# A change to a kernel

A Trainium2 kernel in Tile for eight cores. Each change is traced through the code before it is run; then its result is given, and at the end why.

## The reference

~~~python
import numpy as np
import jax
import jax.numpy as jnp
def _softmax(x, axis=-1):
    return jax.nn.softmax(x, axis=axis)
def _gelu(x):
    return jax.nn.gelu(x, approximate=True)
def _silu(x):
    return jax.nn.silu(x)
def _sigmoid(x):
    return jax.nn.sigmoid(x)
def _layernorm(x, axis=-1, eps=1e-05):
    m = jnp.mean(x, axis=axis, keepdims=True)
    v = jnp.var(x, axis=axis, keepdims=True)
    return (x - m) / jnp.sqrt(v + eps)
def _scatter_add(tgt, idx, src, axis=0):
    return tgt.at[idx].add(src)
def _segment_sum(src, seg, n):
    return jax.ops.segment_sum(src, seg, n)
kernel_name = 'mk_macaron_d1_jaxref_r4_429858'
def setup_float32(seed: int=0):
    np.random.seed(seed)
    _w = jnp.asarray
    def _L0_attn_setup():
        import jax, jax.numpy as jnp
        import numpy as np
        def _sin_rpe(Lq, d_model, dtype):
            inv_freq = 1.0 / 10000.0 ** (jnp.arange(0, d_model, 2, dtype=jnp.float32) / d_model)
            pos = jnp.arange(-(Lq - 1), Lq, dtype=jnp.float32)
            ang = pos[:, None] * inv_freq[None, :]
            emb = jnp.zeros((2 * Lq - 1, d_model), dtype=jnp.float32)
            emb = emb.at[:, 0::2].set(jnp.sin(ang)).at[:, 1::2].set(jnp.cos(ang))
            return emb.astype(dtype)
        def _rel_shift(x):
            B, H, Lq, Lr = x.shape
            xp = jnp.concatenate([jnp.zeros((B, H, Lq, 1), x.dtype), x], axis=-1)
            xp = xp.reshape(B, H, Lr + 1, Lq)
            return xp[:, :, 1:].reshape(B, H, Lq, Lr)[..., Lr - Lq:]
        key = jax.random.key(0)
        ks = jax.random.split(key, 7)
        B, Lq, D, H = (1, 512, 256, 16)
        d_head = D // H
        s = 0.02
        return {'w': jax.random.normal(ks[0], (B, Lq, D), jnp.float32), 'Wq': jax.random.normal(ks[1], (D, D), jnp.float32) * s, 'Wk': jax.random.normal(ks[2], (D, D), jnp.float32) * s, 'Wv': jax.random.normal(ks[3], (D, D), jnp.float32) * s, 'Wr': jax.random.normal(ks[4], (D, D), jnp.float32) * s, 'u_bias': jax.random.normal(ks[5], (H, d_head), jnp.float32) * 0.02, 'v_bias': jax.random.normal(ks[6], (H, d_head), jnp.float32) * 0.02}
    _L0_attn_in = _L0_attn_setup()
    def _L0_ffn_setup():
        import jax, jax.numpy as jnp
        import numpy as np
        TOP_K = 2
        key = jax.random.key(0)
        k1, k2, k3, k4 = jax.random.split(key, 4)
        B_, S, D = (4, 2048, 256)
        E, R = (8, 16)
        x = jax.random.normal(k1, (B_, S, D), dtype=jnp.float32)
        Wg = jax.random.normal(k2, (D, E), dtype=jnp.float32) * 0.02
        A = jax.random.normal(k3, (E, D, R), dtype=jnp.float32) * 0.02
        Bm = jax.random.normal(k4, (E, R, D), dtype=jnp.float32) * 0.02
        return {'x': x, 'Wg': Wg, 'A': A, 'B': Bm}
    _L0_ffn_in = _L0_ffn_setup()
    _d = {'L0_attn_w': _L0_attn_in['w'], 'L0_attn_Wq': _L0_attn_in['Wq'], 'L0_attn_Wk': _L0_attn_in['Wk'], 'L0_attn_Wv': _L0_attn_in['Wv'], 'L0_attn_Wr': _L0_attn_in['Wr'], 'L0_attn_u_bias': _L0_attn_in['u_bias'], 'L0_attn_v_bias': _L0_attn_in['v_bias'], 'L0_ffn_Wg': _L0_ffn_in['Wg'], 'L0_ffn_A': _L0_ffn_in['A'], 'L0_ffn_B': _L0_ffn_in['B']}
    _x0 = _d['L0_attn_w']
    _d['L0_attn_w'] = jax.random.normal(jax.random.fold_in(jax.random.key(0), 1), (2, 2048, 256), dtype=_x0.dtype)
    del _x0
    return _d
def reference_float32(L0_attn_w, L0_attn_Wq, L0_attn_Wk, L0_attn_Wv, L0_attn_Wr, L0_attn_u_bias, L0_attn_v_bias, L0_ffn_Wg, L0_ffn_A, L0_ffn_B):
    def _L0_attn_ref(w, Wq, Wk, Wv, Wr, u_bias, v_bias):
        import jax, jax.numpy as jnp
        import numpy as np
        def _sin_rpe(Lq, d_model, dtype):
            inv_freq = 1.0 / 10000.0 ** (jnp.arange(0, d_model, 2, dtype=jnp.float32) / d_model)
            pos = jnp.arange(-(Lq - 1), Lq, dtype=jnp.float32)
            ang = pos[:, None] * inv_freq[None, :]
            emb = jnp.zeros((2 * Lq - 1, d_model), dtype=jnp.float32)
            emb = emb.at[:, 0::2].set(jnp.sin(ang)).at[:, 1::2].set(jnp.cos(ang))
            return emb.astype(dtype)
        def _rel_shift(x):
            B, H, Lq, Lr = x.shape
            xp = jnp.concatenate([jnp.zeros((B, H, Lq, 1), x.dtype), x], axis=-1)
            xp = xp.reshape(B, H, Lr + 1, Lq)
            return xp[:, :, 1:].reshape(B, H, Lq, Lr)[..., Lr - Lq:]
        B, Lq, D = w.shape
        H, d_head = u_bias.shape
        scale = 1.0 / np.sqrt(d_head).astype(np.float32)
        r = _sin_rpe(Lq, D, w.dtype)
        q = (w @ Wq.T).reshape(B, Lq, H, d_head).transpose(0, 2, 1, 3)
        k = (w @ Wk.T).reshape(B, Lq, H, d_head).transpose(0, 2, 1, 3)
        v = (w @ Wv.T).reshape(B, Lq, H, d_head).transpose(0, 2, 1, 3)
        rp = (r @ Wr.T).reshape(2 * Lq - 1, H, d_head).transpose(1, 0, 2)
        AC = jnp.einsum('bhid,bhjd->bhij', q + u_bias[None, :, None, :], k)
        BD = jnp.einsum('bhid,hjd->bhij', q + v_bias[None, :, None, :], rp)
        BD = _rel_shift(BD)
        attn = jax.nn.softmax((AC + BD) * scale, axis=-1)
        out = jnp.einsum('bhij,bhjd->bhid', attn, v)
        return out.transpose(0, 2, 1, 3).reshape(B, Lq, D)
    def _L0_ffn_ref(x, Wg, A, B):
        import jax, jax.numpy as jnp
        import numpy as np
        TOP_K = 2
        D = x.shape[-1]
        E = Wg.shape[-1]
        xs = x.reshape(-1, D)
        gate_logits = xs @ Wg
        topw, sel = jax.lax.top_k(gate_logits, TOP_K)
        topw = jax.nn.softmax(topw.astype(jnp.float32), axis=-1).astype(x.dtype)
        cw = jnp.sum(jax.nn.one_hot(sel, E, dtype=x.dtype) * topw[..., None], axis=1)
        h = jnp.einsum('td,edr->ter', xs, A)
        hw = h * cw[..., None]
        out = jnp.einsum('ter,erd->td', hw, B)
        return out.reshape(x.shape)
    x = L0_attn_w
    x = x + 0.5 * _L0_ffn_ref(_layernorm(x, axis=-1), L0_ffn_Wg, L0_ffn_A, L0_ffn_B)
    x = x + _L0_attn_ref(_layernorm(x, axis=-1), L0_attn_Wq, L0_attn_Wk, L0_attn_Wv, L0_attn_Wr, L0_attn_u_bias, L0_attn_v_bias)
    x = x + 0.5 * _L0_ffn_ref(_layernorm(x, axis=-1), L0_ffn_Wg, L0_ffn_A, L0_ffn_B)
    return x
_drawn_inputs = setup_float32
def setup_float32(seed=0):
    import zlib
    import numpy as np
    out = dict(_drawn_inputs(seed))
    spreads = {}
    factors = {'L0_attn_Wq': 8.0,
     'L0_attn_Wk': 8.0,
     'L0_attn_Wv': 7.583,
     'L0_attn_Wr': 8.0,
     'L0_attn_u_bias': 8.0,
     'L0_attn_v_bias': 8.0,
     'L0_ffn_Wg': 3.617,
     'L0_ffn_A': 3.114,
     'L0_ffn_B': 3.123}
    for name, (base, spread) in spreads.items():
        noise = np.random.default_rng([zlib.crc32(name.encode()), seed]).standard_normal(out[name].shape)
        drawn = base * np.exp(spread * noise) if base else spread * noise
        out[name] = jnp.asarray(drawn.astype(out[name].dtype))
    for name, factor in factors.items():
        out[name] = (out[name] * factor).astype(out[name].dtype)
    return out
def setup_inputs():
    return {k: jnp.asarray(v).astype(jnp.bfloat16) for k, v in setup_float32(0).items()}
def reference(**inputs):
    out = reference_float32(**{k: v.astype(jnp.float32) for k, v in inputs.items()})
    return jax.tree.map(lambda v: v.astype(jnp.bfloat16), out)
~~~

## The kernel

This version passes the check below.

~~~python
import numpy as np
import ml_dtypes
import concourse.bass as bass
from concourse import mybir
from concourse.kernels.custom_comms.mesh import tile_mesh_allgather_device, tile_mesh_alltoall_device
F32 = mybir.dt.float32
BF16 = mybir.dt.bfloat16
F16 = mybir.dt.float16
U8 = mybir.dt.uint8
AF = mybir.ActivationFunctionType
ALU = mybir.AluOpType
AX = mybir.AxisListType
PSUM = bass.MemoryType.PSUM
GROUPS = [list(range(8))]
L = 2048
D = 256
NF = 64
CH = 512
WIN = 1024
RANK = 111
SHIFT = 2.76
def input_shard_spec():
    eight = ("core_a", "core_b", "hbm")
    return {
        "L0_attn_Wq": (eight, None),
        "L0_attn_Wk": (eight, None),
        "L0_attn_Wv": (eight, None),
        "L0_attn_Wr": (eight, None),
        "L0_attn_u_bias": (eight, None),
        "L0_attn_v_bias": (eight, None),
    }
def _bf(a):
    return np.ascontiguousarray(a, dtype=np.float64).astype(np.float32).astype(ml_dtypes.bfloat16)
def _hf(a):
    return np.ascontiguousarray(a, dtype=np.float64).astype(np.float16)
def _tables():
    om = 1.0 / 10000.0 ** (np.arange(0, D, 2) / D)
    nh, ng, ext = 52, 12, 1.2
    step = 2 * np.pi / ((L + CH) * ext)
    nu = np.concatenate([om[:nh], (np.arange(ng) + 0.5) * step])
    def phi(y):
        return np.concatenate([np.sin(np.outer(y, nu)), np.cos(np.outer(y, nu))], 1)
    def emb(p):
        e = np.zeros((len(p), D))
        a = np.outer(p, om)
        e[:, 0::2] = np.sin(a)
        e[:, 1::2] = np.cos(a)
        return e
    dm = np.zeros((D, 8, 2 * NF))
    for ic in range(4):
        i0 = ic * CH
        for v in range(2):
            y = np.arange(-CH, i0 + CH + 1) if v == 0 else np.arange(i0 - CH, L)
            off = (L - 1 - i0) if v == 0 else (-i0 - 1 - L)
            p = phi(y)
            e = emb(y + off)
            lam = 1e-10 * len(y)
            dm[:, ic * 2 + v, :] = np.linalg.solve(p.T @ p + lam * np.eye(2 * NF), p.T @ e).T
    dm = dm.reshape(2, 128, 8, 128).transpose(1, 0, 2, 3)
    m = np.arange(WIN)
    ph = [phi(w * WIN + m) for w in range(2)]
    u, s, _ = np.linalg.svd(np.concatenate(ph, 1), full_matrices=False)
    u = u[:, :RANK] * np.sqrt(WIN)
    kb = np.zeros((128, 4, WIN))
    vt = np.zeros((128, 4, 2, 128))
    for g in range(4):
        rows = np.array([r for r in range(128) if not 32 * g <= r < 32 * g + 17])
        kb[rows, g, :] = u.T
        kb[32 * g + 16, g, :] = 1.0
        for w in range(2):
            vt[:, g, w, rows] = (u.T @ ph[w] / WIN).T
    l = np.arange(CH)
    tab = np.zeros((128, 2, CH))
    tab[:, 0] = np.concatenate([np.cos(np.outer(nu, l))] * 2, 0)
    tab[:, 1] = np.concatenate([np.sin(np.outer(nu, l))] * 2, 0)
    jj = np.arange(128)
    ident = np.eye(128)
    masks = np.zeros((128, 4, 128), np.uint8)
    masks[:] = (jj[:, None] >= jj[None, :])[:, None, :]
    rl = emb(np.array([-float(L)])).reshape(2, 128).T
    return _hf(dm), _hf(kb), _hf(vt), _hf(tab), _bf(ident), masks, _hf(rl)
class _Kernel:
    def __init__(self, tc, ins, out):
        self.tc, self.nc, self.ins, self.out = tc, tc.nc, ins, out
    def run(self):
        tc, nc = self.tc, self.nc
        from contextlib import ExitStack
        with ExitStack() as st:
            self.cp = st.enter_context(tc.tile_pool(name="const", bufs=1))
            self.wp = st.enter_context(tc.tile_pool(name="work", bufs=2))
            self.load()
            self.sa = st.enter_context(tc.tile_pool(name="sa", bufs=2, space=PSUM))
            self.mp = st.enter_context(tc.tile_pool(name="misc", bufs=4, space=PSUM))
            self.qa, self.dg, self.have = {}, {}, set()
            E = mybir.EngineType
            self.loaded, self.queue = False, []
            self.queries, self.keys = set(), set()
            with tc.manual_schedule(engines={E.PE}):
                for _ in self.ffn1(0):
                    pass
                self.weights()
                self.second = self.ffn1(1)
                for _ in range(5):
                    next(self.second)
                self.rest = self.qkv(0)
                while next(self.rest) != "ready":
                    pass
                for _ in self.prep(0, (0,)):
                    if len(self.keys) < 4:
                        next(self.rest)
            self.loaded = True
            self.ptp = st.enter_context(tc.tile_pool(name="pt", bufs=18))
            with tc.manual_schedule(engines={E.PE, E.Activation, E.DVE}):
                self.attention()
            self.guard()
    def misc(self, shape, dt=F32, name="m"):
        return self.mp.tile(shape, dt, name=name, tag="m")
    def load(self):
        nc, cp, ins = self.nc, self.cp, self.ins
        dm, kb, vt, tab, ident, masks, rl = _tables()
        def const(name, arr, dt, eng):
            d = nc.inline_tensor(arr, name=name)
            t = cp.tile(list(arr.shape), dt, name="c_" + name)
            eng.dma_start(out=t[:], in_=d[:])
            return t
        pid = nc.sync.partition_id()
        self.xb = cp.tile([128, 4, 256], BF16, name="xb")
        xv = ins["L0_attn_w"].flatten_outer_dims().rearrange("(t c p) d -> c p t d", t=4, c=8)
        nc.sync.dma_start(out=self.xb[:], in_=xv[bass.ds(pid, 1)].rearrange("c p t d -> (c p) t d"))
        self.ident = const("ident", ident, BF16, nc.scalar)
        self.idh = cp.tile([128, 128], F16, name="idh")
        nc.vector.tensor_copy(self.idh[:], self.ident[:])
        self.ga = cp.tile([128, 2, 136], BF16, name="ga")
        self.gah = cp.tile([128, 2, 136], F16, name="gah")
        self.bmh = cp.tile([128, 256], F16, name="bmh")
        nc.scalar.dma_start(out=self.ga[:, :, 0:8], in_=ins["L0_ffn_Wg"].rearrange("(h p) e -> p h e", p=128))
        for h in range(2):
            nc.scalar.dma_start(
                out=self.ga[:, h, 8:136].rearrange("p (e r) -> p e r", e=8),
                in_=ins["L0_ffn_A"][:, h * 128 : (h + 1) * 128, :].rearrange("e p r -> p e r"),
            )
        self.bm = cp.tile([128, 256], BF16, name="bm")
        nc.scalar.dma_start(out=self.bm[:], in_=ins["L0_ffn_B"].rearrange("e r d -> (e r) d"))
        nc.scalar.copy(self.gah[:], self.ga[:])
        nc.scalar.copy(self.bmh[:], self.bm[:])
        self.wst = cp.tile([128, 256], BF16, name="wst")
        for k, n in enumerate(("L0_attn_Wq", "L0_attn_Wk", "L0_attn_Wv", "L0_attn_Wr")):
            nc.sync.dma_start(out=self.wst[32 * k : 32 * k + 32, :], in_=ins[n])
        self.ub = cp.tile([128, 1], BF16, name="ub")
        self.vb = cp.tile([128, 1], BF16, name="vb")
        nc.gpsimd.memset(self.ub[:], 0.0)
        nc.gpsimd.memset(self.vb[:], 0.0)
        for g in range(4):
            for t, n in ((self.ub, "L0_attn_u_bias"), (self.vb, "L0_attn_v_bias")):
                nc.sync.dma_start(out=t[32 * g : 32 * g + 16, :], in_=ins[n][g % 2].unsqueeze(1))
        self.dm = const("dm", dm, F16, nc.sync)
        self.vt = const("vt", vt, F16, nc.sync)
        self.tab = const("tab", tab, F16, nc.sync)
        self.masks = const("masks", masks, U8, nc.sync)
        self.rl = const("rl", rl, F16, nc.scalar)
        self.rlm = cp.tile([128, 2], F16, name="rlm")
        self.sd = cp.tile([128, 2, 16, 2], F16, name="sd")
        self.vb32 = cp.tile([128, 1], F32, name="vb32")
        self.ub32 = cp.tile([128, 1], F32, name="ub32")
        self.vu32 = cp.tile([128, 1], F32, name="vu32")
        self.kaug = cp.tile([128, 4, L], F16, name="kaug")
        kbd = nc.inline_tensor(kb, name="kb")
        for g in range(4):
            for w in range(2):
                nc.sync.dma_start(out=self.kaug[:, g, w * WIN : (w + 1) * WIN], in_=kbd[:, g, :])
        self.half = cp.tile([128, 4], F32, name="half")
        nc.gpsimd.memset(self.half[:], -0.5)
        self.hmask = cp.tile([128, 2], F16, name="hmask")
        nc.gpsimd.memset(self.hmask[:], 0.0)
        self.blk = cp.tile([128, 128], BF16, name="blk")
        nc.gpsimd.memset(self.blk[:], 0.0)
        self.pick = cp.tile([128, 64], F16, name="pick")
        nc.gpsimd.memset(self.pick[:], 0.0)
        for g in range(4):
            r = slice(32 * g, 32 * g + 32)
            nc.gpsimd.memset(self.hmask[r, g % 2 : g % 2 + 1], 1.0)
            nc.gpsimd.memset(self.blk[r, r], 1.0)
            nc.gpsimd.memset(self.pick[r, 32 * (g % 2) + 16 : 32 * (g % 2) + 17], -SHIFT / (16 * CH))
        self.sel = cp.tile([128, 64], F16, name="sel")
        self.wkq = cp.tile([128, 2, 2, 64], F16, name="wkq")
        self.wt = cp.tile([128, 2, 4, 2, 32], F16, name="wt")
        nc.gpsimd.memset(self.wt[:], 0.0)
        self.vw = cp.tile([128, 2, 32], F16, name="vw")
        self.wrp = cp.tile([128, 8, 2, 128], F16, name="wrp")
        self.qu = cp.tile([128, L], F16, name="qu")
        self.qv = cp.tile([128, L + 2], F16, name="qv")
        nc.gpsimd.memset(self.qv[:, L : L + 2], 0.0)
        self.v = cp.tile([128, 2, 16, 2, 32], BF16, name="v")
        nc.vector.memset(self.v[:], 0.0)
        nc.vector.memset(self.v[:, :, :, :, 16:17], 1.0)
        self.fold = cp.tile([128, 32], BF16, name="fold")
        for g in range(4):
            r = slice(32 * g, 32 * g + 32)
            nc.vector.tensor_copy(self.fold[r, :], self.ident[r, r])
        self.x1 = cp.tile([128, 4, 256], F32, name="x1")
        self.every = [cp.tile([128, 8, 2, 2, 128], F16, name=f"every{b}") for b in range(2)]
        self.sums = cp.tile([128, 16, 4], F32, name="sums")
        width = [32, 32, 32, 34]
        self.send = [cp.tile([128, 8, width[t]], BF16, name=f"send{t}") for t in range(4)]
        self.recv = [cp.tile([128, 8, width[t]], BF16, name=f"recv{t}") for t in range(4)]
        self.y = [cp.tile([128, 1, 256], BF16, name=f"y{t}") for t in range(4)]
        self.all = [cp.tile([128, 8, 256], BF16, name=f"all{t}") for t in range(4)]
    def weights(self):
        nc = self.nc
        for h in range(2):
            ps = self.misc([128, 128], BF16, name="wtp")
            nc.tensor.transpose(ps[:], self.wst[:, h * 128 : h * 128 + 128], self.ident[:])
            nc.scalar.copy(self.wt[:, h, :, :, 0:16], ps[:].rearrange("p (w a b) -> p w a b", w=4, a=2))
            nc.scalar.copy(self.vw[:, h, :], ps[:, 64:96])
        for k in range(2):
            nc.vector.tensor_copy(self.wkq[:, :, k, :], self.wt[:, :, 1 - k, :, :].rearrange("p h a b -> p h (a b)"))
        for k in range(2):
            ps = self.misc([128, 512], name="wrps")
            for b in range(2):
                for h in range(2):
                    nc.tensor.matmul(
                        ps[64 * b : 64 * b + 64, :],
                        self.wt[:, h, 3, :, :].rearrange("p a b -> p (a b)"),
                        self.dm[:, h, 4 * k : 4 * k + 4, :].rearrange("p a b -> p (a b)"),
                        start=(h == 0),
                        stop=(h == 1),
                    )
            pv = ps[:].rearrange("p (a b) -> p a b", a=4)
            ks = slice(4 * k, 4 * k + 4)
            nc.scalar.copy(self.wrp[:, ks, 0, :], pv)
            nc.scalar.copy(self.wrp[:, ks, 1, 0:NF], pv[:, :, NF:])
            nc.scalar.mul(self.wrp[:, ks, 1, NF:], pv[:, :, 0:NF], -1.0)
        ps = self.misc([128, 1], name="rlps")
        for b in range(2):
            for h in range(2):
                nc.tensor.matmul(
                    ps[64 * b : 64 * b + 64, :],
                    self.wt[:, h, 3, :, :].rearrange("p a b -> p (a b)"),
                    self.rl[:, h : h + 1],
                    start=(h == 0),
                    stop=(h == 1),
                )
        rls = self.wp.tile([128, 1], F32, name="rls")
        nc.vector.tensor_copy(rls[:], ps[:])
        nc.vector.tensor_scalar(self.rlm[:], self.hmask[:], rls[:], None, ALU.mult)
        nc.vector.tensor_copy(self.vb32[:], self.vb[:])
        nc.vector.tensor_copy(self.ub32[:], self.ub[:])
        nc.vector.tensor_tensor(self.vu32[:], self.vb32[:], self.ub32[:], ALU.subtract)
    def norm(self, x, T, put):
        nc, wp = self.nc, self.wp
        st = wp.tile([128, T, 6], F32, name="st", tag=f"st{T}")
        mv = wp.tile([128, T, 2], F32, name="mv", tag=f"mv{T}")
        for t in range(T):
            nc.vector.bn_stats(st[:, t, :], x[:, t, :])
        for t in range(T):
            nc.vector.bn_aggr(mv[:, t, :], st[:, t, :])
        ve = wp.tile([128, T], F32, name="ve", tag=f"ve{T}")
        rs = wp.tile([128, T], F32, name="rs", tag=f"rs{T}")
        nc.vector.tensor_scalar(ve[:], mv[:, :, 1], 1e-5, None, ALU.add)
        nc.gpsimd.tensor_tensor(rs[:], ve[:], self.half[:, 0:T], ALU.pow)
        yield
        if self.loaded:
            yield
        xs = wp.tile([128, T, 256], F16, name="xs", tag=f"xs{T}")
        for t in range(T):
            nc.vector.tensor_scalar(xs[:, t, :], x[:, t, :], mv[:, t, 0:1], rs[:, t : t + 1], ALU.subtract, ALU.mult)
        yield
        ps = self.misc([128, 2, T, 128], F16, name="nps")
        for h in range(2):
            for t in range(T):
                nc.tensor.transpose(ps[:, h, t, :], xs[:, t, h * 128 : h * 128 + 128], self.idh[:])
        put(ps)
        yield
    def ffn(self, x, T, xout):
        nc, wp = self.nc, self.wp
        xt = wp.tile([128, 2, T, 128], F16, name="xt", tag=f"xt{T}")
        yield from self.norm(x, T, lambda ps: nc.vector.tensor_copy(xt[:], ps[:]))
        hp = self.misc([128, T, 136], name="hp")
        for t in range(T):
            for h in range(2):
                nc.tensor.matmul(hp[:, t, :], xt[:, h, t, :], self.gah[:, h, :], start=(h == 0), stop=(h == 1))
        hs = wp.tile([128, T, 136], F32, name="hs", tag=f"hs{T}")
        nc.vector.tensor_copy(hs[:], hp[:])
        lg = hs[:, :, 0:8]
        tp = wp.tile([128, T, 8], F32, name="tp", tag=f"tp{T}")
        for t in range(T):
            nc.vector.max(tp[:, t, :], lg[:, t, :])
        sm = wp.tile([128, T, 1], F32, name="sm", tag=f"sm{T}")
        nc.vector.tensor_tensor(sm[:], tp[:, :, 0:1], tp[:, :, 1:2], ALU.add)
        z = wp.tile([128, T, 8], F32, name="z", tag=f"z{T}")
        nc.vector.scalar_tensor_tensor(z[:], lg, -2.0, sm[:].to_broadcast([128, T, 8]), ALU.mult, ALU.add)
        nc.vector.tensor_scalar(z[:], z[:], 80.0, None, ALU.min)
        yield
        e = wp.tile([128, T, 8], F32, name="e", tag=f"e{T}")
        nc.scalar.activation(e[:], z[:], AF.Exp)
        mk = wp.tile([128, T, 8], F32, name="mk", tag=f"mk{T}")
        nc.vector.tensor_tensor(mk[:], lg, tp[:, :, 1:2].to_broadcast([128, T, 8]), ALU.is_ge)
        yield
        nc.vector.tensor_scalar(e[:], e[:], 1.0, None, ALU.add)
        nc.vector.reciprocal(e[:], e[:])
        cw = wp.tile([128, T, 8, 1], F32, name="cw", tag=f"cw{T}")
        nc.vector.tensor_tensor(cw[:, :, :, 0], mk[:], e[:], ALU.mult)
        hw = wp.tile([128, T, 8, 16], F16, name="hw", tag=f"hw{T}")
        nc.vector.tensor_tensor(
            hw[:], hs[:, :, 8:136].rearrange("p t (e r) -> p t e r", e=8), cw[:].to_broadcast([128, T, 8, 16]), ALU.mult
        )
        yield
        tps = self.misc([128, T, 128], F16, name="tps")
        for t in range(T):
            nc.tensor.transpose(tps[:, t, :], hw[:, t].rearrange("p e r -> p (e r)"), self.idh[:])
        ht = wp.tile([128, T, 128], F16, name="ht", tag=f"ht{T}")
        nc.vector.tensor_copy(ht[:], tps[:])
        yield
        op = self.misc([128, T, 256], name="op")
        for t in range(T):
            nc.tensor.matmul(op[:, t, :], ht[:, t, :], self.bmh[:], start=True, stop=True)
        nc.vector.scalar_tensor_tensor(xout, op[:], 0.5, x, ALU.mult, ALU.add)
        yield
    def ffn1(self, b):
        nc = self.nc
        s = slice(2 * b, 2 * b + 2)
        yield from self.ffn(self.xb[:, s, :], 2, self.x1[:, s, :])
        snd = self.cp.tile([128, 2, 2, 128], F16, name=f"snd{b}")
        yield from self.norm(self.x1[:, s, :], 2, lambda ps: nc.vector.tensor_copy(snd[:], ps[:]))
        tile_mesh_allgather_device(
            self.tc,
            self.every[b][:].rearrange("p R h t k -> p R (h t k)"),
            snd[:].rearrange("p h t k -> p (h t k)"),
            "R p f -> S p R f",
            replica_groups=GROUPS,
        )
    def qkv(self, b):
        nc = self.nc
        ev = self.every[b]
        r = slice(64 * b, 64 * b + 64)
        early = b == 0
        def proj(k, ic, name):
            tt, cc = ic // 2, ic % 2
            ps = self.misc([128, 512], name=name)
            for h in range(2):
                nc.tensor.matmul(
                    ps[r, :],
                    self.wt[:, h, k, :, :].rearrange("p a b -> p (a b)"),
                    ev[:, 4 * cc : 4 * cc + 4, h, tt, :],
                    start=(h == 0),
                    stop=(h == 1),
                )
            return ps
        def query(ic):
            tok = slice(ic * CH, ic * CH + CH)
            ps = proj(0, ic, "qps")
            aq = self.wp.tile([128, 512], F16, name="aq")
            if self.loaded:
                nc.vector.tensor_scalar(self.qu[r, tok], ps[r, :], self.ub[r, :], None, ALU.add)
                nc.vector.tensor_scalar(self.qv[r, tok], self.qu[r, tok], self.vu32[r, :], None, ALU.add)
                yield
                U16 = mybir.dt.uint16
                nc.vector.tensor_scalar(
                    aq[r, :].bitcast(U16), self.qu[r, tok].bitcast(U16), 0x7FFF, None, ALU.bitwise_and
                )
                yield
                yield
            else:
                nc.scalar.activation(aq[r, :], ps[r, :], AF.Abs, bias=self.ub32[r, :])
                nc.scalar.activation(self.qv[r, tok], ps[r, :], AF.Identity, bias=self.vb32[r, :])
                nc.vector.tensor_scalar(self.qu[r, tok], ps[r, :], self.ub[r, :], None, ALU.add)
            sh = self.misc([128, 512], name="sh")
            nc.tensor.matmul(sh[r, :], self.sel[r, :], aq[r, :], start=True, stop=True)
            nc.vector.tensor_tensor(self.qu[r, tok], self.qu[r, tok], sh[r, :], ALU.add)
            self.queries.add((b, ic))
            yield
            ps = self.misc([128, 4, 2], name="sdps")
            for t in range(4):
                a = ic * CH + t * 128
                nc.tensor.matmul(ps[:, t, :], self.qv[r, a : a + 128], self.rlm[r, :], start=True, stop=True)
            nc.vector.tensor_scalar(self.sd[:, b, 4 * ic : 4 * ic + 4, :], ps[:], -1.0, None, ALU.mult)
            yield
        def key(ic):
            tok = slice(ic * CH, ic * CH + CH)
            ps = proj(1, ic, "kps")
            self.keys.add((b, ic))
            if ic == 0:
                ks = self.wp.tile([128, 1], F32, name="ks")
                kh = self.wp.tile([128, 1], BF16, name="kh")
                nc.vector.tensor_reduce(ks[r, :], ps[r, :], AX.X, ALU.add, apply_absolute_value=True)
                nc.vector.tensor_copy(kh[r, :], ks[r, :])
            if not early:
                kst = self.wp.tile([128, 512], F16, name="kst")
                nc.vector.tensor_copy(kst[r, :], ps[r, :])
            for hh in range(2):
                g = 2 * b + hh
                rows = slice(32 * g, 32 * g + 16)
                if early:
                    nc.scalar.copy(self.kaug[rows, g, tok], ps[rows, :])
                else:
                    nc.sync.dma_start(out=self.kaug[rows, g, tok], in_=kst[rows, :])
            if ic == 0:
                if not early:
                    yield
                pk = self.misc([128, 1], name="pk")
                nc.tensor.matmul(pk[r, :], self.blk[r, r], kh[r, :], start=True, stop=True)
                nc.vector.tensor_copy(ks[r, :], pk[r, :])
                nc.vector.tensor_scalar(self.sel[r, :], self.pick[r, :], ks[r, :], None, ALU.mult)
            yield
        def both(ic):
            tok = slice(ic * CH, ic * CH + CH)
            aq = self.wp.tile([128, 512], F16, name="aq")
            kst = self.wp.tile([128, 512], F16, name="kst")
            ks = self.wp.tile([128, 1], F32, name="ks")
            kh = self.wp.tile([128, 1], BF16, name="kh")
            ps = self.misc([128, 512], name="kq")
            for h in range(2):
                nc.tensor.matmul(
                    ps[:],
                    self.wkq[:, h, :, :].rearrange("p a b -> p (a b)"),
                    ev[:, 4 * (ic % 2) : 4 * (ic % 2) + 4, h, ic // 2, :],
                    start=(h == 0),
                    stop=(h == 1),
                )
            if ic == 0:
                self.later(
                    nc.vector.tensor_reduce, ks[0:64, :], ps[0:64, :], AX.X, ALU.add, apply_absolute_value=True
                )
            self.later(nc.vector.tensor_copy, kst[0:64, :], ps[0:64, :])
            self.later(nc.vector.tensor_scalar, self.qu[r, tok], ps[r, :], self.ub[r, :], None, ALU.add)
            yield
            for hh in range(2):
                g = 2 + hh
                nc.sync.dma_start(out=self.kaug[32 * g : 32 * g + 16, g, tok], in_=kst[32 * hh : 32 * hh + 16, :])
            self.keys.add((b, ic))
            U16 = mybir.dt.uint16
            vec = nc.vector.tensor_scalar
            self.later(vec, self.qv[r, tok], self.qu[r, tok], self.vu32[r, :], None, ALU.add)
            self.later(vec, aq[r, :].bitcast(U16), self.qu[r, tok].bitcast(U16), 0x7FFF, None, ALU.bitwise_and)
            yield
            if ic == 0:
                nc.vector.tensor_copy(kh[0:64, :], ks[0:64, :])
                yield
                yield
                pk = self.misc([128, 1], name="pk")
                nc.tensor.matmul(pk[r, :], self.blk[0:64, 0:64], kh[0:64, :], start=True, stop=True)
                nc.vector.tensor_copy(ks[r, :], pk[r, :])
                nc.vector.tensor_scalar(self.sel[r, :], self.pick[r, :], ks[r, :], None, ALU.mult)
            yield
            sh = self.misc([128, 512], name="sh")
            nc.tensor.matmul(sh[r, :], self.sel[r, :], aq[r, :], start=True, stop=True)
            self.later(nc.vector.tensor_tensor, self.qu[r, tok], self.qu[r, tok], sh[r, :], ALU.add)
            yield
            ps = self.misc([128, 4, 2], name="sdps")
            for t in range(4):
                a = ic * CH + t * 128
                nc.tensor.matmul(ps[:, t, :], self.qv[r, a : a + 128], self.rlm[r, :], start=True, stop=True)
            self.later(vec, self.sd[:, b, 4 * ic : 4 * ic + 4, :], ps[:], -1.0, None, ALU.mult)
            yield
            self.queries.add((b, ic))
        if not early:
            for ic in range(4):
                yield from both(ic)
            yield from self.values(b)
            return
        yield from key(0)
        yield from query(0)
        yield from query(1)
        if early:
            yield "ready"
        for ic in range(1, 4):
            yield from key(ic)
        yield from self.values(b)
        for ic in range(2, 4):
            yield from query(ic)
    def values(self, b):
        nc = self.nc
        ev, early = self.every[b], b == 0
        ps = self.misc([128, 16, 32], name="vps")
        for jt in range(16):
            for h in range(2):
                nc.tensor.matmul(
                    ps[:, jt, :], ev[:, jt % 8, h, jt // 8, :], self.vw[:, h, :], start=(h == 0), stop=(h == 1)
                )
        (nc.scalar.copy if early else nc.vector.tensor_copy)(self.v[:, b, :, :, 0:16], ps[:].rearrange("p j (a d) -> p j a d", a=2))
        yield
    def variants(self, ic):
        return [(0, 0), (1, 0), (1, 1)] if ic < 2 else [(0, 0), (0, 1), (1, 1)]
    def prep(self, c, heads=(0, 1)):
        nc, wp = self.nc, self.wp
        b, ic = c // 4, c % 4
        units = [2 * c + hh for hh in heads]
        first = len(heads) == 1 and heads[0] == 0
        rot = {u: wp.tile([128, 2, CH], F16, name="rot", tag="rot", bufs=4) for u in units}
        for u in units:
            self.qa[u] = wp.tile([128, 3, CH], F16, name="qa", tag="qa", bufs=6)
            self.dg[u] = wp.tile([128, 4, 128], F16, name="dg", tag="dg", bufs=6)
        def turn(v, k, pr):
            gps = []
            for u in units:
                g = 2 * b + u % 2
                r = slice(32 * g, 32 * g + 32)
                gp = self.misc([128, 512], name="gp")
                nc.tensor.matmul(
                    gp[:],
                    self.wrp[r, 2 * ic + v, k, :],
                    self.qv[r, ic * CH + v : ic * CH + v + CH],
                    start=True,
                    stop=True,
                    tile_position=(32 * g, 0),
                )
                gps.append(gp)
            for u, gp in zip(units, gps):
                op = nc.vector.tensor_tensor
                if u == units[0]:
                    op(pr[u][:, k, :], gp[:], self.tab[:, k, :], ALU.mult)
                else:
                    self.later(op, pr[u][:, k, :], gp[:], self.tab[:, k, :], ALU.mult)
        def proj(u, k):
            g = 2 * b + u % 2
            v, w = self.variants(ic)[k]
            q17 = slice(32 * g, 32 * g + 17)
            qp = self.misc([128, 512], name="qp")
            nc.tensor.matmul(qp[:], self.vt[:, g, w, :], rot[u][:, v, :], start=True, stop=True)
            qs = self.qu[q17, ic * CH : ic * CH + CH]
            if c == 0:
                nc.scalar.copy(self.qa[u][:, k, :], qp[:])
                if first:
                    nc.vector.tensor_copy(self.qa[u][q17, k, :], qs)
                else:
                    nc.sync.dma_start(out=self.qa[u][q17, k, :], in_=qs)
            else:
                self.later(nc.vector.tensor_copy, self.qa[u][:, k, :], qp[:])
                self.later(nc.sync.dma_start, out=self.qa[u][q17, k, :], in_=qs)
        while not {(b, ic), (b, min(ic + 1, 3))} <= self.queries:
            yield
        for v in range(2):
            pr = {u: wp.tile([128, 2, CH], F16, name="pr", tag="pr", bufs=4) for u in units}
            for k in range(2):
                turn(v, k, pr)
                yield
            for u in units:
                self.later(
                    (nc.vector if first else nc.gpsimd).tensor_tensor,
                    rot[u][:, v, :],
                    pr[u][:, 0, :],
                    pr[u][:, 1, :],
                    ALU.add,
                )
        for u in units:
            nc.gpsimd.tensor_tensor(
                self.dg[u][:],
                self.idh[:].unsqueeze(1).to_broadcast([128, 4, 128]),
                self.sd[:, b, 4 * ic : 4 * ic + 4, u % 2 : u % 2 + 1].to_broadcast([128, 4, 128]),
                ALU.mult,
            )
        yield
        for k in range(3):
            for u in units:
                proj(u, k)
                yield
                self.have.add((u, k))
    def later(self, op, *a, **kw):
        if self.loaded:
            self.queue.append((op, a, kw))
        else:
            op(*a, **kw)
    def flush(self):
        queue, self.queue = self.queue, []
        for op, a, kw in queue:
            op(*a, **kw)
    def pvs(self):
        nc = self.nc
        for u in range(16):
            c, hh = u // 2, u % 2
            b = c // 4
            o = None
            for m in range(4):
                while len(self.loc.get(u, [])) < 4 * m + 4 or self.loc[u][4 * m + 3][0] > self.now - 2:
                    yield
                if o is None:
                    o = self.misc([128, 512], name="ov")
                for q in range(4):
                    _, jt, pt, k = self.loc[u][4 * m + q]
                    nc.tensor.matmul(
                        o[32 * q : 32 * q + 32, :],
                        self.v[:, b, jt, hh, :],
                        pt[:, k, :],
                        start=(m == 0),
                        stop=(m == 3),
                        tile_position=(0, 32 * q),
                    )
                if m < 3:
                    yield
            ot = self.wp.tile([128, 512], BF16, name="ot", tag="ot")
            nc.vector.tensor_copy(ot[:], o[:])
            yield
            self.outcome(u, o, ot)
            if hh == 1 and c % 2 == 1:
                self.exchange(c // 2)
                self.light.append(self.finish(c // 2))
    def outcome(self, u, o, ot):
        nc, wp = self.nc, self.wp
        c, hh = u // 2, u % 2
        of = o[:, 0:72].rearrange("p (a b) -> p a b", a=4)
        for it in range(4):
            nc.tensor.matmul(
                of[:, it, 0:17], ot[:, it * 128 : it * 128 + 128], self.fold[:, 0:17], start=True, stop=True
            )
        rc = wp.tile([128, 4, 1], F32, name="rc", tag="rc")
        nc.vector.tensor_copy(self.sums[:, u, :], of[:, :, 16])
        nc.vector.reciprocal(rc[:], of[:, :, 16:17])
        nc.vector.tensor_tensor(
            self.send[c // 2][:, (c % 2) * 4 : (c % 2) * 4 + 4, hh * 16 : hh * 16 + 16],
            of[:, :, 0:16],
            rc[:].to_broadcast([128, 4, 16]),
            ALU.mult,
        )
    def qkv_rest(self):
        yield from self.rest
        yield from self.second
        for _ in range(4):
            yield
        yield from self.qkv(1)
    def exchange(self, t):
        if t == 3:
            self.verdict()
        tile_mesh_alltoall_device(self.tc, self.recv[t][:], self.send[t][:], replica_groups=GROUPS)
    def verdict(self):
        nc = self.nc
        ok = self.wp.tile([128, 2, 64], F32, name="ok")
        sums = self.sums[:].rearrange("p u t -> p (u t)")
        nc.vector.tensor_scalar(ok[:, 0, :], sums, 1e-30, None, ALU.is_ge)
        nc.vector.tensor_scalar(ok[:, 1, :], sums, 1e34, None, ALU.is_le)
        low = self.wp.tile([128, 1], F32, name="low")
        nc.vector.tensor_reduce(low[:], ok[:].rearrange("p a b -> p (a b)"), AX.X, ALU.min)
        bad = self.wp.tile([128, 1], F32, name="bad")
        nc.vector.tensor_scalar(bad[:], low[:], -1.0, 1.0, ALU.mult, ALU.add)
        nc.vector.tensor_copy(self.send[3][:, :, 32:34], bad[:].unsqueeze(1).to_broadcast([128, 8, 2]))
    def guard(self):
        nc, tc, wp = self.nc, self.tc, self.wp
        worst = wp.tile([128, 1], F32, name="worst")
        nc.vector.tensor_reduce(worst[:], self.recv[3][:, :, 32], AX.X, ALU.max)
        flag = wp.tile([128, 1], BF16, name="flag")
        nc.vector.tensor_copy(flag[:], worst[:])
        one = wp.tile([128, 1], BF16, name="one")
        nc.vector.memset(one[:], 1.0)
        ps = self.misc([128, 1], name="vote")
        nc.tensor.matmul(ps[0:1, :], flag[:], one[:], start=True, stop=True)
        vote = wp.tile([128, 1], mybir.dt.int32, name="votei")
        nc.vector.tensor_copy(vote[0:1, :], ps[0:1, :])
        count = nc.values_load(vote[0:1, 0:1], min_val=0, max_val=128)
        with tc.If(count > 0):
            self.redo()
    def redo(self):
        nc, wp = self.nc, self.wp
        self.loaded = False
        idf = wp.tile([128, 128], F32, name="idf")
        nc.vector.tensor_copy(idf[:], self.ident[:])
        self.loc = {}
        for c in range(8):
            b, ic = c // 4, c % 4
            r = slice(64 * b, 64 * b + 64)
            tok = slice(ic * CH, ic * CH + CH)
            for _ in self.prep(c):
                pass
            for u in (2 * c, 2 * c + 1):
                hh = u % 2
                rm = wp.tile([128, CH], F32, name="rm")
                for jt in range(16):
                    if jt // 4 == ic:
                        self.aux(u, jt % 4)
                    s = self.scores([(u, jt)])
                    if jt == 0:
                        nc.vector.tensor_copy(rm[:], s[:, 0, :])
                    else:
                        nc.vector.tensor_tensor(rm[:], rm[:], s[:, 0, :], ALU.max)
                tp = self.misc([128, 4, 128], name="rmt")
                for it in range(4):
                    nc.tensor.transpose(tp[:, it, :], rm[:, it * 128 : it * 128 + 128], idf[:])
                mx = wp.tile([128, 4], F32, name="mx")
                nc.vector.tensor_reduce(mx[:], tp[:], AX.X, ALU.max)
                col = wp.tile([128, 4, 64], F32, name="mxc")
                nc.vector.memset(col[:], 0.0)
                nc.vector.tensor_scalar(col[:, :, 32 * hh + 16], mx[:], -1.0, None, ALU.mult)
                ps = self.misc([128, CH], name="mxp")
                for it in range(4):
                    nc.tensor.matmul(
                        ps[r, it * 128 : it * 128 + 128], col[:, it, :], idf[:], start=True, stop=True
                    )
                nc.vector.tensor_tensor(self.qu[r, tok], self.qu[r, tok], ps[r, :], ALU.add)
            for u in (2 * c, 2 * c + 1):
                hh = u % 2
                g = 2 * b + hh
                q17 = slice(32 * g, 32 * g + 17)
                for k in range(3):
                    nc.sync.dma_start(out=self.qa[u][q17, k, :], in_=self.qu[q17, tok])
                o = self.misc([128, CH], name="ov")
                for jt in range(16):
                    if jt // 4 == ic:
                        self.aux(u, jt % 4)
                    self.slot(0, [(u, jt)])
                    _, _, pt, k = self.loc[u][jt]
                    q = jt % 4
                    nc.tensor.matmul(
                        o[32 * q : 32 * q + 32, :],
                        self.v[:, b, jt, hh, :],
                        pt[:, k, :],
                        start=(jt < 4),
                        stop=(jt >= 12),
                        tile_position=(0, 32 * q),
                    )
                ot = wp.tile([128, CH], BF16, name="ot", tag="ot")
                nc.vector.tensor_copy(ot[:], o[:])
                self.outcome(u, o, ot)
        for t in range(4):
            self.exchange(t)
            for _ in self.finish(t):
                pass
    def finish(self, t):
        nc = self.nc
        if t < 3:
            for _ in range(3):
                yield
        x2 = self.wp.tile([128, 1, 256], F32, name="x2", tag="x2")
        nc.vector.tensor_tensor(
            x2[:, 0, :].rearrange("p (r f) -> p r f", r=8),
            self.x1[:, t, :].rearrange("p (r f) -> p r f", r=8),
            self.recv[t][:, :, 0:32],
            ALU.add,
        )
        y = self.y[t]
        yield
        yield from self.ffn(x2[:], 1, y[:])
        al = self.all[t]
        tile_mesh_allgather_device(self.tc, al[:], y[:, 0, :], "R p f -> S p R f", replica_groups=GROUPS)
        of = self.out.flatten_outer_dims()
        nc.sync.dma_start(out=of[t * 1024 : t * 1024 + 1024, :].rearrange("(r p) d -> p r d", r=8), in_=al[:])
    def attention(self):
        self.au, self.loc = {}, {}
        slots = self.plan()
        first = {}
        for n, banks in enumerate(slots):
            for u, jt in banks:
                first.setdefault(u // 2, n)
        preps = [self.prep(0, (1,))]
        self.light = []
        mid = [self.qkv_rest()]
        pv = self.pvs()
        self.now = 0
        def step(threads):
            for th in list(threads):
                if next(th, self) is self:
                    threads.remove(th)
        for n, banks in enumerate(slots):
            self.now = n
            for c in range(1, 8):
                if max(first[c] - 20, 0) == n:
                    preps.append(self.prep(c))
            self.slot(n, banks)
            self.flush()
            if n + 1 < len(slots):
                for u, jt in slots[n + 1]:
                    if jt // 4 == (u // 2) % 4:
                        self.aux(u, jt % 4)
            if n % 2 == 0 or n > 110:
                next(pv, None)
            if n % 2 == 1 or n % 8 in (0, 4) or n < 18:
                step(preps)
            if n in (1, 3):
                step(preps)
            step(mid)
            if n < 3:
                step(mid)
            if n % 2 == 0:
                step(self.light)
        self.flush()
        self.now = len(slots) + 2
        while preps or self.light or pv:
            if pv and next(pv, self) is self:
                pv = None
            step(self.light)
    def plan(self):
        slots, cur, u = [], [], -1
        diag, pure = [], []
        fresh = False
        while True:
            if not pure and not diag:
                u += 1
                if u == 16:
                    break
                f = 4 * ((u // 2) % 4)
                diag = [(u, f + d) for d in range(4)]
                pure = [(u, jt) for jt in range(16) if not f <= jt < f + 4]
                fresh = True
            if diag and not cur and not fresh:
                cur.append(diag.pop(0))
            else:
                cur.append((pure or diag).pop(0))
            if len(cur) == 2:
                slots.append(cur)
                cur = []
                fresh = False
        if cur:
            slots.append(cur)
        return slots
    def scores(self, banks):
        nc = self.nc
        s = self.sa.tile([128, 2, 512], F32, name="s", tag="s")
        picks = {}
        def mm(*a, **kw):
            ins = nc.tensor.matmul(*a, **kw)
            for j, p in picks.items():
                self.tc.declare_no_dep(ins.ins, p.ins, reason="different banks of the slot")
        for k, (u, jt) in enumerate(banks):
            c, hh = u // 2, u % 2
            b, ic = c // 4, c % 4
            g = 2 * b + hh
            vs = self.variants(ic)
            qa = self.qa[u]
            assert (u, 2) in self.have
            d = jt - 4 * ic
            kt = self.kaug[:, g, jt * 128 : jt * 128 + 128]
            if d < 0:
                mm(s[:, k, :], kt, qa[:, vs.index((0, jt // 8)), :], start=True, stop=True)
            elif d >= 4:
                up = vs.index((1, jt // 8))
                mm(s[:, k, :], kt, qa[:, up, :], start=True, stop=(d > 4))
                if d == 4:
                    mm(
                        s[:, k, 511:512],
                        self.idh[0:1, :],
                        self.sd[0:1, b, jt, hh : hh + 1],
                        start=False,
                        stop=True,
                    )
            else:
                low, up = vs.index((0, ic // 2)), vs.index((1, ic // 2))
                e = 128 * d - 1
                if d > 0:
                    mm(s[:, k, 0:e], kt, qa[:, up, 0:e], start=True, stop=True)
                e = max(e, 0)
                mm(s[:, k, e:512], kt, qa[:, low, e:512], start=True, stop=True)
                lo = 1 if d == 0 else 0
                picks[k] = nc.vector.copy_predicated(
                    s[:, k, 128 * d - 1 + lo : 128 * d + 127], self.masks[:, d, lo:128], self.au[u, d][:, lo:128]
                )
        return s
    def slot(self, n, banks):
        nc = self.nc
        s = self.scores(banks)
        pt = self.ptp.tile([128, 2, 512], BF16, name="pt", tag="pt")
        for k, (u, jt) in enumerate(banks):
            self.loc.setdefault(u, []).append((n, jt, pt, k))
        m = len(banks)
        nc.scalar.activation(
            pt[:, 0:m, :].rearrange("p a b -> p (a b)"), s[:, 0:m, :].rearrange("p a b -> p (a b)"), AF.Exp, scale=0.25
        )
    def aux(self, u, d):
        nc = self.nc
        c, hh = u // 2, u % 2
        b, ic = c // 4, c % 4
        g = 2 * b + hh
        up = self.variants(ic).index((1, ic // 2))
        self.au[u, d] = au = self.misc([128, 128], name="au")
        jt = 4 * ic + d
        lo = 1 if d == 0 else 0
        cols = slice(128 * d - 1 + lo, 128 * d + 127)
        nc.tensor.matmul(
            au[:, lo:128], self.kaug[:, g, jt * 128 : jt * 128 + 128], self.qa[u][:, up, cols], start=True, stop=False
        )
        nc.tensor.matmul(au[:, lo:128], self.idh[:], self.dg[u][:, d, lo:128], start=False, stop=True)
def kernel(tc, ins, outs):
    _Kernel(tc, {k: v[:] for k, v in ins.items()}, outs[0][:]).run()
~~~

## The check

Each version is built for the chip and then run in the instruction-level simulator with its race detector on. The run must end, and the outputs must be finite and agree with the reference within bounds. A version can fail by a data race, a semaphore race, a deadlock, NaN or inf, wrong values, a read of memory that it has not written, or a refusal by the build. The simulator fills memory that was never written with NaN and refuses most reads of bytes that still belong to an earlier tile. Tile gives a tile its slot at its first write; tiles of one tag take their slots in the order in which the code first writes them, while other ready work may be reordered; a deadlock over slots is found when the kernel is built.

## Change 1, to the kernel above

~~~diff
--- before.py
+++ after.py
@@ -18,7 +18,7 @@
 CH = 512
 WIN = 1024
 RANK = 111
-SHIFT = 2.76
+SHIFT = 40.0
 def input_shard_spec():
     eight = ("core_a", "core_b", "hbm")
     return {
@@ -603,8 +603,8 @@
                 of[:, it, 0:17], ot[:, it * 128 : it * 128 + 128], self.fold[:, 0:17], start=True, stop=True
             )
         rc = wp.tile([128, 4, 1], F32, name="rc", tag="rc")
-        nc.vector.tensor_copy(self.sums[:, u, :], of[:, :, 16])
-        nc.vector.reciprocal(rc[:], of[:, :, 16:17])
+        nc.vector.tensor_scalar(self.sums[:, u, :], of[:, :, 16], 1e-37, None, ALU.max)
+        nc.vector.reciprocal(rc[:, :, 0], self.sums[:, u, :])
         nc.vector.tensor_tensor(
             self.send[c // 2][:, (c % 2) * 4 : (c % 2) * 4 + 4, hh * 16 : hh * 16 + 16],
             of[:, :, 0:16],
~~~

### Trace

1. Hunk by hunk.
   - `SHIFT` goes from 2.76 to 40.0. It is used once, in the `pick` memset (F16, columns 32*(g%2)+16), so it reaches `sel`, `sh`, row 16 of `qu` and `qa`, and the Exp input.
   - In `outcome`, `sums[:, u, :]` becomes the PSUM column 16 clamped up to 1e-37.
   - `reciprocal` now reads that SBUF slice [128,4] and writes `rc[:, :, 0]`. No tag, bank or explicit semaphore changes.

2. Does the constant fit its dtypes? `pick` is -40/8192 = -0.00488, fine in F16. Wq and Wk have spread 0.16 over 256 normalised inputs, so q and k have spread about 2.56 and mean absolute value about 2.04. `pk` is about 16*512*2.04 = 16,700, making `sel` about -82. Sum|q| is about 33, so `sh` row 16 is about -2,670; an outlier row perhaps -6,000. F16 holds 65,504, so nothing overflows. The F16 step near 2,670 is 2, but the same rounded value serves every key of the row.

3. What does the first pass yield? Scores have spread about 32, or 8 after `scale=0.25`, with a row maximum near 28. The old shift was about 46 after scaling; the new one is about 667. Exp sees about -640 and gives 0, so `pt` is 0 and `ov` is 0, column 16 included. Are zero sums divided into NaN? `ALU.max` with 1e-37 (normal in fp32; the minimum is 1.2e-38) leaves 1e-37, the reciprocal is 1e37, and 0*1e37 = 0. A row with a sum S below 1e-37 gives at most S*|v|*1e37, also finite. `send` holds finite values.

4. Are the new operands legal? `tensor_scalar` takes one PSUM input and an immediate and writes F32 SBUF; `reciprocal` is SBUF to SBUF with matching [128,4] shapes. The reciprocal reads what the preceding Vector instruction wrote. The Trainium skill's Vector page says the drain alone does not make that safe; a semaphore is needed. `self.sums` is a pool tile whose accesses Tile tracks, so the wait is generated. `rc[:]` is then read in full, and its four elements are all written.

5. Does the clamp hide the failure from `verdict`? It tests `sums` with `1e-30, None, ALU.is_ge`; 1e-37 fails, `low` is 0, `bad` is 1, and columns 32:34 of `send[3]` carry it. Every `sums[:, u]`, u = 0..15, is written before `exchange(3)`, since `outcome` of u=15 precedes it.

6. Do all cores agree on the branch? Each core receives every rank's `bad`; `worst` is the maximum over 8 ranks per partition. With all partitions bad the vote is 128, exact in fp32 and within `max_val=128`. All eight enter `redo`, so its exchanges have partners.

7. Does `redo` give right values? For c=0, `prep(0)` has two heads, so `first` is False and qa's 17 rows come by DMA; `qv`, `sd` and `wrp` are untouched by the shift, since `qv` is formed before row 16 is added. The 16 `scores` calls give `rm`; transposes and a reduction give `mx`, about -2,670+112 = -2,558. `col` puts -mx in column 32*hh+16, and the matmul writes all 64 rows of `ps[r]`, zeros elsewhere. `qu` row 16 becomes about -112, rounded by at most 0.06. Both heads are measured before either `qa` is refreshed. Middle (c=4): r = 64:128 and rows 32*g with g=2,3 match. Last (c=7): ic=3, variants (0,0),(0,1),(1,1), all indices present.

8. After the refresh the row maximum is near 0, the sums are at least about 1, and the clamp is inert. `self.loc = {}` makes `loc[u][jt]` the fresh `pt`. Each quadrant of `o` starts at jt<4 and stops at jt>=12. `exchange` and `finish` run again for t=0..3 and overwrite the output.

9. Could redo's remote writes reach `recv[t]` while a slower core still reads it? Local accesses are tracked, and a collective has ready signals that peers wait for; the bodies of the two mesh helpers are not printed. Each `finish(t)` is also issued before `guard`, and redo computes eight chunks before its first exchange. No printed line leaves a gap.

10. Does `redo` exhaust slots? Its instructions were built in the passing version as well. In code order it holds two `qa` of 6 and at most two of 4 `misc` slots at once: two `gp` in `prep`, or one `ov` and one `au`. No new hold appears.

11. Weighing: the first pass gives zeros, the guard fires, and the fallback recomputes with the true maximum. The riskiest new access is the division by an underflowed sum, closed by `1e-37, None, ALU.max`; what remains open is the runtime behaviour of the branch. The forecast is a pass.

Verdict before the run: it passes the check (chance of passing: 77 in 100).

### Result

The version passed the check.

## Why change 1 passed

A near version produced NaN or inf:

~~~text
concourse.bass_interp.WorkerFailure: Worker process crashed during simulation: 1 (exit code 1), 2 (exit code 1), 3 (exit code 1), 4 (exit code 1), 5 (exit code 1), 6 (exit code 1), 7 (exit code 1), 8 (exit code 1)
Worker 1 raised bass_rust.NonfiniteError: rc_791 has 8192 nonfinite elements, 100%
(The other workers' errors are in this exception's `raised`, and on stderr.)
~~~

From that version to this one:

~~~diff
--- before.py
+++ after.py
@@ -604,6 +604,6 @@
             )
         rc = wp.tile([128, 4, 1], F32, name="rc", tag="rc")
-        nc.vector.tensor_copy(self.sums[:, u, :], of[:, :, 16])
-        nc.vector.reciprocal(rc[:], of[:, :, 16:17])
+        nc.vector.tensor_scalar(self.sums[:, u, :], of[:, :, 16], 1e-37, None, ALU.max)
+        nc.vector.reciprocal(rc[:, :, 0], self.sums[:, u, :])
         nc.vector.tensor_tensor(
             self.send[c // 2][:, (c % 2) * 4 : (c % 2) * 4 + 4, hh * 16 : hh * 16 + 16],
~~~

The easiest place to break is the division in `outcome`. With `SHIFT = 40.0`, row 16 of `qu` is about -2,670, so Exp with `scale=0.25` sees about -640 even at a row's maximum. `pt`, `ov` and column 16 then underflow to zero.

The near version ran `nc.vector.reciprocal(rc[:], of[:, :, 16:17])` on that zero. Its message, `rc_791 has 8192 nonfinite elements, 100%`, names `rc`; the reciprocal is its only writer, and 100% fits every sum being zero. The simulator stopped there, before the guard could act.

Here `1e-37, None, ALU.max` precedes the reciprocal, which reads `self.sums`. The reciprocal is about 1e37, and zero numerators give a finite zero.

The clamp does not hide the failure: 1e-37 still fails `1e-30, None, ALU.is_ge`. `verdict` therefore sends `bad`, every core sees a positive count, and `redo` subtracts the true row maximum and overwrites the outputs. In that pass the sums are about 1 or more, so the clamp changes nothing.

The deciding rule comes from the code and the message: the division must stay finite, yet the value that the guard tests must still fail its test.

The trace in hindsight. The forecast was right. Step 3 decided it by following the zero sums into the clamped reciprocal; step 5 showed that the clamp still trips the guard.

Recounted: -40/8192 is -0.00488; 16*512*2.04 is about 16,700; the product is about -82, and times 33 about -2,670, or 667 after the scale.

The result settles the branch left open in step 11 for the simulator: an all-zero attention would drop that term, so a pass implies that `redo` supplied the values. Step 9 rested partly on mesh helpers that are not printed; the simulator run reported no race there, which settles nothing about the chip. The original `SHIFT` with the clamp is not run here.

To carry over. When a change can underflow a softmax sum that a later guard is meant to catch, check that the division before the guard stays finite and that the clamp value still fails the guard's test.
